# A change to a kernel

A Trainium2 kernel in raw Bass. Each change is traced through the code before it is run; then its result is given, and at the end why.

## The inputs

From the reference program:

~~~python
kernel_name = 'mk_rec_standalone_d1_rec_r8_a6d737'
_drawn_inputs = setup_inputs
def setup_inputs(seed: int=0):
    np.random.seed(seed)
    _w = jnp.asarray
    def _rec_inputs():
        import jax
        import jax.numpy as jnp
        _rk = jax.random.key(seed)
        r_x = -0.000112629 + 1.00026 * jax.random.normal(jax.random.fold_in(_rk, 1), (1024, 50, 300), jnp.float32)
        r_label_embedding = -1.64977e-06 + 0.999867 * jax.random.normal(jax.random.fold_in(_rk, 2), (1024, 200, 300), jnp.float32)
        return (r_x, r_label_embedding)
    r_x, r_label_embedding = _rec_inputs()
    def _L0_rec_setup():
        import jax, jax.numpy as jnp
        import numpy as np
        E, U, C, T, N, B, K = (300, 300, 4, 8, 50, 512, 200)
        P = E * (E - 1) // 2
        PAD = jnp.float32(-2 ** 32 + 1)
        def _attn_pool(x, mask, w_a, b_a, w_b):
            score = jnp.exp((x @ w_a + b_a) @ w_b)
            score = jnp.where(mask == 0, PAD, score)
            p = jax.nn.softmax(score, axis=1)
            return jnp.einsum('bne,bn->be', x, p[..., 0])
        key = jax.random.key(seed)
        ks = jax.random.split(key, 20)
        s = 0.02
        return {'x': jax.random.normal(ks[0], (B, N, E), jnp.float32), 'label_embedding': jax.random.normal(ks[1], (B, K, U), jnp.float32), 'w1': jax.random.normal(ks[2], (E, T), jnp.float32) * s, 'b1': jnp.zeros((T,), jnp.float32), 'w2': jax.random.normal(ks[3], (T, 1), jnp.float32) * s, 'w3': jax.random.normal(ks[4], (E, T), jnp.float32) * s, 'b3': jnp.zeros((T,), jnp.float32), 'w4': jax.random.normal(ks[5], (T, 1), jnp.float32) * s, 'w5': jax.random.normal(ks[6], (2 * E, E), jnp.float32) * s, 'b5': jnp.zeros((E,), jnp.float32), 'w6': jax.random.normal(ks[7], (E, E), jnp.float32) * s, 'b6': jnp.zeros((E,), jnp.float32), 'w7': jax.random.normal(ks[8], (P, E), jnp.float32) * s, 'b7': jnp.zeros((E,), jnp.float32), 'w8': jax.random.normal(ks[9], (2 * E, U), jnp.float32) * s, 'b8': jnp.zeros((U,), jnp.float32), 'v': jax.random.uniform(ks[10], (E, C), jnp.float32)}
    _L0_rec_all = _L0_rec_setup()
    _L0_rec_in = {k: v for k, v in _L0_rec_all.items() if k in ('w1', 'b1', 'w2', 'w3', 'b3', 'w4', 'w5', 'b5', 'w6', 'b6', 'w7', 'b7', 'w8', 'b8', 'v')}
    del _L0_rec_all
    return {'r_x': r_x, 'r_label_embedding': r_label_embedding, 'L0_rec_w1': _L0_rec_in['w1'], 'L0_rec_b1': _L0_rec_in['b1'], 'L0_rec_w2': _L0_rec_in['w2'], 'L0_rec_w3': _L0_rec_in['w3'], 'L0_rec_b3': _L0_rec_in['b3'], 'L0_rec_w4': _L0_rec_in['w4'], 'L0_rec_w5': _L0_rec_in['w5'], 'L0_rec_b5': _L0_rec_in['b5'], 'L0_rec_w6': _L0_rec_in['w6'], 'L0_rec_b6': _L0_rec_in['b6'], 'L0_rec_w7': _L0_rec_in['w7'], 'L0_rec_b7': _L0_rec_in['b7'], 'L0_rec_w8': _L0_rec_in['w8'], 'L0_rec_b8': _L0_rec_in['b8'], 'L0_rec_v': _L0_rec_in['v']}
def setup_inputs(seed=0):
    import zlib
    import numpy as np
    out = dict(_drawn_inputs(seed))
    spreads = {'L0_rec_b1': (0.0, 0.8),
     'L0_rec_b3': (0.0, 0.8),
     'L0_rec_b5': (0.0, 0.1),
     'L0_rec_b6': (0.0, 0.1),
     'L0_rec_b7': (0.0, 0.1),
     'L0_rec_b8': (0.0, 0.1)}
    factors = {'L0_rec_w1': 8.0, 'L0_rec_w2': 8.0, 'L0_rec_w3': 8.0, 'L0_rec_w4': 8.0}
    for name, (base, spread) in spreads.items():
        noise = np.random.default_rng([zlib.crc32(name.encode()), seed]).standard_normal(out[name].shape)
        drawn = base * np.exp(spread * noise) if base else spread * noise
        out[name] = jnp.asarray(drawn.astype(out[name].dtype))
    for name, factor in factors.items():
        out[name] = (out[name] * factor).astype(out[name].dtype)
    return out
~~~

## The kernel

This version passes the check below. Parts that the changes do not touch are left out, as marked.

~~~python
from contextlib import ExitStack
import concourse.bass as bass
from concourse import mybir
F32 = mybir.dt.float32
U32 = mybir.dt.uint32
BF16 = mybir.dt.bfloat16
F32R = mybir.dt.float32r
ALU = mybir.AluOpType
ACT = mybir.ActivationFunctionType
AX = mybir.AxisListType
P = 128
PAD = float(-2 ** 32 + 1)
def rec_kernel(nc, x, label, w1, b1, w2, w3, b3, w4, w5, b5, w6, b6, w7, b7, w8, b8, v, out):
    B, N, E = x.shape
    K = label.shape[1]
    HID = w1.shape[1]
    VC = v.shape[1]
    PAIRS = E * (E - 1) // 2
    NBT = B // P
    CHUNKS = [(c * P, min(P, E - c * P)) for c in range((E + P - 1) // P)]
    NCH = len(CHUNKS)
    UB = P // 2
    T = N // 2
    NS = B // UB
    XSLOTS = 3
    XPRE, XBODY, XLOOPS = 4, 6, 2
    XPOST = NS - XPRE - XBODY * XLOOPS
    MAX_AT, NORM_AT = 3, 12
    EXP_AT, OUT_AT = 3, 11
    ACT_STEPS = (13, 24)
    FOLD_AT = 13
    PE_STEPS = (3, 7)
    HALVES = ((0, (T + 1) // 2), ((T + 1) // 2, T))
    DG, AG = 4, 2
    DGS, AGS = -(-T // DG), -(-T // AG)
    assert DGS % 2 == 1 and AGS % 2 == 1 and XBODY % 6 == 0 and XPRE % 2 == 0
    KB = 13
    BLK = P * KB
    NBLK = (PAIRS + BLK - 1) // BLK
    LASTP = (PAIRS - (NBLK - 1) * BLK) // KB
    assert LASTP * KB == PAIRS - (NBLK - 1) * BLK
    TB = 3
    BODY = 2 * TB
    LOOPS = (NBLK - 1) // BODY
    REST = NBLK - BODY * LOOPS
    assert NBLK % 2 == 1 and NBLK % TB == 0 and REST % 2 == 1
    GROUPS = [(0, 3), (3, 3), (6, 2)]
    NB = max(n for _, n in GROUPS)
    WC = 4
    SPLIT = (3, 2, 1)
    PAIRS_BY = 11
    OUT8_BY = 6
    KNEXT = 10
    LR = 10
    LC = K // LR
    LSLOTS = 5
# ... lines 57 to 59 left out
    with ctx:
        def sb(name, shape, dt=F32):
            return ctx.enter_context(nc.sbuf_tensor(name, shape, dt))
        def sem(name):
            return ctx.enter_context(nc.semaphore(name))
# ... lines 65 to 67 left out
        xslot = [stream[:, 0:T * E], stream[:, T * E:2 * T * E], w7ring[:, 0:T * E]]
        xslot = [a.rearrange("p (t e) -> p t e", e=E) for a in xslot]
# ... lines 70 to 75 left out
        def take(cols, end):
            at[0] += cols
            assert at[0] <= end
            return cross[:, at[0] - cols:at[0]]
        def weights_half(h, end):
            n = HALVES[h][1] - HALVES[h][0]
            return take(n * P, end).rearrange("p (t h b) -> p t h b", t=n, h=2)
# ... lines 83 to 92 left out
        w5sb = take(2 * NCH * E, 2 * NB * BLK).rearrange("p (c e) -> p c e", e=E)
        ubc = take(2 * (E + 1), 2 * NB * BLK).rearrange("p (h e) -> p h e", h=2)
        onehot = take(UB, 2 * NB * BLK)
        cT = [sb(f"cT{k}", [P, NB * P]) for k in range(TB)]
        cHL = [sb(f"cHL{k}", [P, 2, NB * P], F32R) for k in range(TB)]
        wHL = [sb(f"wHL{k}", [P, 2, WC * E], F32R) for k in range(2)]
        score = sb("score", [P, NB, K])
# ... lines 100 to 104 left out
        w6nat, w6T = setup[:, 0:NCH * E], setup[:, NCH * E:2 * NCH * E]
        w5T = setup[:, 0:2 * NCH * E].rearrange("p (h c e) -> p h c e", h=2, c=NCH)
        w6nat, w6T = (a.rearrange("p (c e) -> p c e", e=E) for a in (w6nat, w6T))
        w8a = h_all[:, 0:NCH, :]
        w68 = h_all[:, NCH:2 * NCH, :]
        bcol = sb("bcol", [P, 2, NCH])
        gcol = sb("gcol", [P, NBLK, KB])
        ident = sb("ident", [P, P])
        ones = sb("ones", [P, P])
        brow = sb("brow", [P, E])
        B_OUT, B5, B8, B7 = range(4)
# ... lines 116 to 120 left out
        small = sb("small", [P, XSLOTS, 2, 3 * T + 8])
        w1T = flat[0:HID, 0:3, :].rearrange("p a e -> p (a e)")[:, 0:2 * (E + 1)].rearrange(
            "p (h e) -> p h e", h=2)
        vT = products[0:VC].rearrange("p a b e -> p (a b e)")[:, 0:2 * E].bitcast(F32)
        w2sb = sb("w2sb", [HID, 2])
        gflat = nc.dram_tensor("g_flat", [1, PAIRS], F32, kind="Internal").ap()
        dots = [small[:, k, :, 0:T] for k in range(XSLOTS)]
        expo = [small[:, k, :, T:2 * T] for k in range(XSLOTS)]
        prob = [small[:, k, :, 2 * T:3 * T] for k in range(XSLOTS)]
        maxi = [small[:, k, :, 3 * T:3 * T + 1] for k in range(XSLOTS)]
# ... lines 131 to 136 left out
        bank = [ctx.enter_context(nc.psum_tensor(f"bank{k}", [P, 512], F32)) for k in range(8)]
        acc = bank[0:NB]
        turned = bank[3:3 + TB]
        side = bank[6:8]
        absolutes = bank[2:6]
        small_in = sem("small_in")
        w_in = sem("w_in")
        consts = sem("consts")
        vconsts = sem("vconsts")
        set_mm = sem("set_mm")
        set_ev = sem("set_ev")
        g_stored = sem("g_stored")
        g_in = sem("g_in")
        x_in = [sem(f"x_in{k}") for k in range(XSLOTS)]
        half_used = sem("half_used")
        dots_done = sem("dots_done")
        abs_done = sem("abs_done")
        exp_done = sem("exp_done")
        max_done = sem("max_done")
        prob_raw = sem("prob_raw")
        prob_done = sem("prob_done")
        weights_done = sem("weights_done")
        pool_out = sem("pool_out")
        fold_mm = sem("fold_mm")
        fold_ev = sem("fold_ev")
# ... lines 162 to 181 left out
        STEPS = (1, 2)
        CH_BT = sum(STEPS)
        SMALL_LOADS = 3 * 2 + 2 + 2
        W_LOADS = 5 * 2 + 3 + 2 * NCH
        FOLD = 6 * NCH + 1
        def at_tile(t, m):
            return t[:, m, :] if isinstance(m, int) else t[:, bass.ds(m, 1), :].rearrange("p o e -> p (o e)")
# ... lines 189 to 194 left out
            def __init__(self, i, k):
                self.i, self.k = i, k
                self.n = i * XBODY + k
                self.slot, self.half = k % XSLOTS, k % 2
                self.m = i * (XBODY // 2) + k // 2
                self.landed = (i * (XBODY // XSLOTS) + (k // XSLOTS + 1)) * 16
                self.first = isinstance(i, int) and k == 0
                self.second = isinstance(i, int) and k == 1
            def prev(self, d):
                return Tile(self.i, self.k - d)
        def chain_under(tile):
            if tile.half:
                return [(tile.m, 0, 0)]
            return [] if tile.first else [(tile.prev(1).m, 1, step) for step in range(STEPS[1])]
        def pooling_tiles(eng):
            for k in range(XPRE):
                yield Tile(0, k)
            with eng.Fori(0, XLOOPS) as i:
                for k in range(XPRE, XPRE + XBODY):
                    yield Tile(i, k)
            for k in range(NS - XPOST, NS):
                yield Tile(0, k)
        def split_chunk(g, k):
            return k // WC if k // WC < SPLIT[g] else None
# ... lines 219 to 221 left out
        def _(sp):
            def rows_in(dst, src, s):
                full = E // P
                sp.dma_start(dst[:, 0:full, :], src[0:full * P, :].rearrange("(c p) n -> p c n", p=P)).then_inc(s, 16)
                sp.dma_start(dst[0:E - full * P, full, :], src[full * P:E, :]).then_inc(s, 16)
# ... lines 227 to 239 left out
            for k, b in ((B5, b5), (B8, b8), (B7, b7)):
                sp.dma_start(brow[32 * k:32 * k + 1, :], row(b)).then_inc(w_in, 16)
            for k, b in enumerate((b5, b6)):
                for c, (o, n) in enumerate(CHUNKS):
                    sp.dma_start(bcol[0:n, k, c:c + 1], col(b)[o:o + n, :],
                                 allow_slow_non_contiguous=True).then_inc(w_in, 16)
            for n in range(1, XSLOTS):
                sp.dma_start(xslot[n], x_v[n]).then_inc(x_in[n], 16)
            sp.wait_ge(set_ev, 5 + NCH)
            share = -(-(E - 1) // (NS - XSLOTS))
            for n in range(XSLOTS, NS):
                sp.wait_ge(half_used, 2 * (n - XSLOTS + 1))
                sp.dma_start(xslot[n % XSLOTS], x_v[n]).then_inc(x_in[n % XSLOTS], 16)
                for i in range((n - XSLOTS) * share, min((n - XSLOTS + 1) * share, E - 1)):
                    sp.dma_start(gflat[:, row_start[i]:row_start[i + 1]],
                                 gram[i % P:i % P + 1, i // P, i + 1:E]).then_inc(g_stored, 16)
            sp.wait_ge(g_stored, 16 * (E - 1))
            sp.wait_ge(consts, 1)
            full = (NBLK - 1) * BLK
            sp.dma_start(gcol[:, 0:NBLK - 1, :],
                         gflat[:, 0:full].rearrange("o (n p k) -> p (o n) k", p=P, k=KB)).then_inc(g_in, 16)
            sp.dma_start(gcol[0:LASTP, NBLK - 1, :],
                         gflat[:, full:PAIRS].rearrange("o (p k) -> (o p) k", k=KB)).then_inc(g_in, 16)
# ... lines 263 to 277 left out
            def step(ins):
                ki[0] += 1
                ins.then_inc(consts, 1)
                pool.wait_ge(consts, ki[0])
# ... lines 282 to 306 left out
        def _(pe):
            pe.wait_ge(consts, 6)
            pe.wait_ge(small_in, 16 * SMALL_LOADS)
            for hd in range(2):
                for c, (o, n) in enumerate(CHUNKS):
                    mm = pe.transpose(bank[2 + hd][0:HID, o:o + n], w1nat[0:n, hd, c, :], ident[0:n, 0:n])
                mm.then_inc(set_mm, 1)
            for c, (o, n) in enumerate(CHUNKS):
                mm = pe.transpose(bank[4][0:VC, o:o + n], vnat[0:n, c, :], ident[0:n, 0:n])
            mm.then_inc(set_mm, 1)
            pe.wait_ge(set_ev, 3)
            pe.wait_ge(vconsts, 3)
            for hd in range(2):
                pe.matmul(bank[6 + hd][:, 0:E + 1], w2bc[:, hd, :], w1T[:, hd, :],
                          start=True, stop=True).then_inc(set_mm, 1)
            for c, (o, n) in enumerate(CHUNKS):
                pe.matmul(bank[2 + c][0:n, 0:E], vT[:, o:o + n], vT, start=True, stop=True).then_inc(set_mm, 1)
            def tturn(dst, src):
                for c, (o, n) in enumerate(CHUNKS):
                    mm = pe.transpose(dst[0:n, c * P:(c + 1) * P], src[:, o:o + n], ident[:])
                return mm
            def spread_row(dst, k):
                o = 32 * k
                return pe.matmul(dst[:, 0:E], ones[o:o + 1, :], brow[o:o + 1, :], start=True, stop=False)
            def rows_mm(dst, lhs, rhs, bias, nlhs):
                mm = spread_row(dst, bias)
                for q in range(nlhs):
                    n = CHUNKS[q % NCH][1]
                    mm = pe.matmul(dst[:, 0:E], lhs(q)[0:n, :], rhs[0:n, q, :], start=False, stop=(q == nlhs - 1))
                return mm
            def chain(m, s, step):
                if step == 0:
                    pe.wait_ge(pool_out, m * 2 + s + 1)
                pe.wait_ge(chain_ev, m * CH_BT + s + step)
                dst = side[step % 2]
                if step == 0:
                    mm = tturn(dst, flat[:, s, :])
                else:
                    pools = lambda q: turnT[:, q % NCH, q // NCH, :]
                    rows_mm(dst, pools, w5sb, B5, 2 * NCH)
                    mm = rows_mm(side[0], pools, w568, B_OUT, 2 * NCH)
                mm.then_inc(chain_mm, 1)
            pe.wait_ge(w_in, 16 * W_LOADS)
            pe.wait_ge(set_ev, 5 + NCH)
            fold = bank[0:2] + bank[6:8]
            steps = iter(range(FOLD))
            def fold_step(made):
                j = next(steps)
                if max(made, j - len(fold) + 1) > 0:
                    pe.wait_ge(fold_ev, max(made, j - len(fold) + 1))
                return fold[j % len(fold)]
            for c, (o, n) in enumerate(CHUNKS):
                dst = fold_step(0)
                for q, (oq, nq) in enumerate(CHUNKS):
                    mm = pe.transpose(dst[0:n, oq:oq + nq], w6nat[0:nq, q, o:o + n], ident[0:nq, 0:nq])
                mm.then_inc(fold_mm, 1)
            for q, (oq, nq) in enumerate(CHUNKS):
                dst = fold_step(NCH)
                for c, (o, n) in enumerate(CHUNKS):
                    mm = pe.matmul(dst[0:nq, 0:E], w6T[0:n, c, oq:oq + nq], w8a[0:n, c, :],
                                   start=(c == 0), stop=(c == NCH - 1))
                mm.then_inc(fold_mm, 1)
            for hd in range(2):
                for c, (o, n) in enumerate(CHUNKS):
                    dst = fold_step(0)
                    for q, (oq, nq) in enumerate(CHUNKS):
                        mm = pe.transpose(dst[0:n, oq:oq + nq], w5sb[0:nq, hd * NCH + q, o:o + n],
                                          ident[0:nq, 0:nq])
                    mm.then_inc(fold_mm, 1)
            for hd in range(2):
                for q, (oq, nq) in enumerate(CHUNKS):
                    dst = fold_step(4 * NCH)
                    for c, (o, n) in enumerate(CHUNKS):
                        mm = pe.matmul(dst[0:nq, 0:E], w5T[0:n, hd, c, oq:oq + nq], w68[0:n, c, :],
                                       start=(c == 0), stop=(c == NCH - 1))
                    mm.then_inc(fold_mm, 1)
            dst = fold_step(2 * NCH)
            pe.matmul(dst[0:1, 0:E], ones[32 * B8:32 * B8 + 1, 0:1], brow[32 * B8:32 * B8 + 1, :],
                      start=True, stop=False)
            for k, w in ((0, w68), (1, w8a)):
                for c, (o, n) in enumerate(CHUNKS):
                    mm = pe.matmul(dst[0:1, 0:E], bcol[0:n, k, c:c + 1], w[0:n, c, :], start=False,
                                   stop=(k == 1 and c == NCH - 1))
            mm.then_inc(fold_mm, 1)
            pe.wait_ge(fold_ev, FOLD)
            for tile in pooling_tiles(pe):
                steps = chain_under(tile)
                if not tile.first and not tile.second:
                    pe.wait_ge(pool_out, tile.n - 1)
                for h, (t0, t1) in enumerate(HALVES):
                    pe.wait_ge(weights_done, tile.n * 2 + (h + 1))
                    for t in range(t0, t1):
# ... lines 399 to 401 left out
                            chain(*steps.pop(0))
                    mm.then_inc(half_used, 1)
                assert not steps
            for step in range(STEPS[1]):
                chain(NBT - 1, 1, step)
            loads = [0, 0]
            for g, (b0, nb) in enumerate(GROUPS):
                blk0, tile0 = g * NBLK, g * NBLK * KB
                def turn(blk, k):
                    if k == 0:
                        pe.wait_ge(c_ready, blk[0] + (blk0 + blk[1] + 1))
                    q = (tile0 + blk[1] * KB + k) % TB
                    for b in range(nb):
                        mm = pe.transpose(turned[q][:, b * P:(b + 1) * P],
                                          cblk[(blk0 + blk[1]) % 2][:, b, k:BLK:KB], ident[:])
                    mm.then_inc(turned_done, 1)
                def contract(blk, i, k, landed, np_):
                    slot, q = (blk0 + blk) % 2, (tile0 + blk * KB + k) % TB
                    last = blk == NBLK - 1 and k == KB - 1
# ... lines 421 to 460 left out
                def tile_step(i, blk, k, landed, np_):
                    ahead = blk * KB + k + 2
                    if not isinstance(i, int) or ahead < NBLK * KB:
                        turn((i * BODY, ahead // KB), ahead % KB)
                    contract(blk, i, k, landed, np_)
# ... lines 466 to 491 left out
        def _(act):
            def cp(dst, src):
                return nc.scalar.activation(dst, src, ACT.Copy)
            def absolute(tile, t):
                grp, r = t // AG, t % AG
                if r == 0 and not (tile.first and grp < 2):
                    act.wait_ge(abs_done, tile.n * AGS + (grp - 1))
                ins = nc.scalar.activation(absolutes[(tile.half + grp) % 2 * AG + r][:, 0:E],
                                           xslot[tile.slot][:, t, :], ACT.Abs,
                                           accum_out=absum[:, tile.slot, t:t + 1])
                if r == AG - 1 or t == T - 1:
                    ins.then_inc(abs_done, 1)
            def exps(tile):
                act.wait_ge(dots_done, (tile.n + 1) * (2 * DGS))
                for hd in range(2):
                    ins = nc.scalar.activation(expo[tile.slot][:, hd, :], dots[tile.slot][:, hd, :], ACT.Exp,
                                               bias=ubc[:, hd, E:E + 1])
                ins.then_inc(exp_done, 1)
            def softexp(tile):
                k = tile.slot
                act.wait_ge(max_done, tile.n + 1)
                for hd in range(2):
                    ins = nc.scalar.activation(prob[k][:, hd, :], expo[k][:, hd, :], ACT.Exp,
                                               bias=nmax[k][:, hd, :], accum_out=part[k][:, hd, :])
                ins.then_inc(prob_raw, 1)
            def turned_out(dst3, src):
                cp(dst3[:, 0:NCH - 1], src[:, 0:(NCH - 1) * P].rearrange("p (c b) -> p c b", b=P))
                n = CHUNKS[-1][1]
                return cp(dst3[0:n, NCH - 1], src[0:n, (NCH - 1) * P:NCH * P])
            def pools_turned(src, s):
                for c, (_, n) in enumerate(CHUNKS):
                    ins = cp(turnT[0:n, c, :, s * UB:(s + 1) * UB],
                             src[0:n, c * P:(c + 1) * P].rearrange("p (h b) -> p h b", h=2))
                return ins
            def chain_out(m, s, step):
                act.wait_ge(chain_mm, m * CH_BT + (s + step + 1))
                src = side[step % 2]
                if step == 0:
                    ins = pools_turned(src, s)
                else:
                    cp(at_tile(h_all, m), src[:, 0:E])
                    ins = cp(at_tile(out8, m), side[0][:, 0:E])
                ins.then_inc(chain_ev, 1)
            def pools_out(m, s):
                act.wait_ge(half_used, m * 4 + (2 * s + 2))
                cp(flat[:, s, :], bank[s][:, 0:E]).then_inc(pool_out, 1)
            def fold_outs():
                fold = bank[0:2] + bank[6:8]
                places = [w6T[0:n, c, :] for c, (_, n) in enumerate(CHUNKS)]
                places += [w68[0:n, c, :] for c, (_, n) in enumerate(CHUNKS)]
                places += [w5T[0:n, hd, c, :] for hd in range(2) for c, (_, n) in enumerate(CHUNKS)]
                places += [w568[0:n, hd * NCH + c, :] for hd in range(2) for c, (_, n) in enumerate(CHUNKS)]
                places += [brow[32 * B_OUT:32 * B_OUT + 1, :]]
                for j, place in enumerate(places):
                    act.wait_ge(fold_mm, j + 1)
                    cp(place, fold[j % len(fold)][0:place.shape[0], 0:E]).then_inc(fold_ev, 1)
                    yield
            full = (NBLK - 1) * BLK
            w7_v = w7[0:full, :].rearrange("(n p k) e -> n p (k e)", p=P, k=KB)
            w7_last = w7[full:PAIRS, :].rearrange("(p k) e -> p (k e)", k=KB)
            def load(slot, blk):
                act.dma_start(w7blk[slot], w7_v[blk] if isinstance(blk, int) else
                              w7_v[bass.ds(blk, 1)].rearrange("o p c -> (o p) c")).then_inc(w7_in[slot], 16)
            def load_last(slot):
                cut = LASTP // 16 * 16
                act.dma_start(w7blk[slot][0:cut], w7_last[0:cut]).then_inc(w7_in[slot], 16)
                act.dma_start(w7blk[slot][cut:LASTP], w7_last[cut:LASTP]).then_inc(w7_in[slot], 16)
            act.wait_ge(set_ev, 5 + NCH)
            fold_out = fold_outs()
            for tile in pooling_tiles(act):
                before = [] if tile.first else [tile.prev(1)]
                chains = chain_under(before[0]) if before else []
                if before:
                    exps(before[0])
                act.wait_ge(x_in[tile.slot], tile.landed)
                for t in range(T):
                    absolute(tile, t)
                    if tile.first and t >= FOLD_AT or tile.second and EXP_AT < t <= EXP_AT + FOLD - (T - FOLD_AT):
                        next(fold_out)
                    if t == EXP_AT and before:
                        softexp(before[0])
                    if t == OUT_AT and before and not before[0].first:
                        pools_out(tile.prev(2).m, tile.half)
                    if t in ACT_STEPS and chains:
                        chain_out(*chains.pop(0))
                assert not chains
            exps(Tile(0, NS - 1))
            softexp(Tile(0, NS - 1))
            pools_out(NBT - 1, 0)
            load(0, 0)
            for step in chain_under(Tile(0, NS - 1)):
                chain_out(*step)
            pools_out(NBT - 1, 1)
            for step in range(STEPS[1]):
                chain_out(NBT - 1, 1, step)
            act.wait_ge(g_in, 32)
            loads = [0, 0]
            for g, (b0, nb) in enumerate(GROUPS):
                blk0, tile0, used = g * NBLK, g * NBLK * KB, g * (NBLK - 1)
                s0, s1 = blk0 % 2, (blk0 + 1) % 2
                def scaled(tiles, blk, k, gblk, np_):
                    act.wait_ge(turned_done, tiles + (tile0 + blk * KB + k + 1))
                    q = (tile0 + blk * KB + k) % TB
                    dst = cT[q] if split_chunk(g, k) is None else cHL[q][:, 0]
                    nc.scalar.activation(dst[0:np_, 0:nb * P], turned[q][0:np_, 0:nb * P], ACT.Copy,
                                         scale=gblk[0:np_, k:k + 1]).then_inc(cT_done, 1)
                def w7_high(i, blk, chunk, landed, np_=P):
                    c = chunks0[g] + blk * SPLIT[g] + chunk
                    if chunk == 0:
                        act.wait_ge(w7_in[(blk0 + blk) % 2], landed)
                    if c > 0:
                        act.wait_ge(split_used, i * (BODY * SPLIT[g]) + c)
                    nc.scalar.activation(wHL[c % 2][0:np_, 0, :],
                                         w7blk[(blk0 + blk) % 2][0:np_, chunk * WC * E:(chunk + 1) * WC * E],
                                         ACT.Copy).then_inc(wH_done, 1)
                def w7_highs(i, blk, k, landed, np_=P, np_next=P):
                    if k % WC == 1 and k // WC + 1 < SPLIT[g]:
                        w7_high(i, blk, k // WC + 1, None, np_)
                    if k == KNEXT and landed is not None:
                        w7_high(i, blk + 1, 0, landed, np_next)
# ... lines 612 to 649 left out
        def _(dve):
            nc.vector.memset(ones[:], 1.0).then_inc(vconsts, 1)
            nc.vector.memset(padv[:], PAD).then_inc(vconsts, 1)
            dve.wait_ge(small_in, 16 * SMALL_LOADS)
            nc.vector.tensor_copy(w2bc, w2sb[:].unsqueeze(2).to_broadcast([HID, 2, P])).then_inc(vconsts, 1)
            for hd in range(2):
                dve.wait_ge(set_mm, hd + 1)
                nc.vector.tensor_copy(w1T[:, hd, 0:E], bank[2 + hd][0:HID, 0:E]).then_inc(set_ev, 1)
            dve.wait_ge(set_mm, 3)
            nc.vector.tensor_copy(vT, bank[4][0:VC, 0:E]).then_inc(set_ev, 1)
            for hd in range(2):
                dve.wait_ge(set_mm, 4 + hd)
                nc.vector.tensor_copy(ubc[:, hd, :], bank[6 + hd][:, 0:E + 1]).then_inc(set_ev, 1)
            for c, (o, n) in enumerate(CHUNKS):
                dve.wait_ge(set_mm, 6 + c)
                nc.vector.tensor_copy(gram[0:n, c, :], bank[2 + c][0:n, 0:E]).then_inc(set_ev, 1)
            dve.wait_ge(set_ev, 5 + NCH)
            SWAP = [q ^ 1 for q in range(32)]
            def score_row(tile, q):
                hd, t = q // T, q % T
                grp, r = hd * DGS + t // DG, t % DG
                if r == 0 and not (tile.first and grp < 2):
                    dve.wait_ge(dots_done, tile.n * (2 * DGS) + (grp - 1))
                ins = nc.vector.scalar_tensor_tensor(
                    out=products[:, grp % 2, r, :], in0=xslot[tile.slot][:, t, :], scalar=1.0,
                    in1=ubc[:, hd, 0:E], op0=ALU.mult, op1=ALU.mult,
                    accum_out=dots[tile.slot][:, hd, t:t + 1])
                if r == DG - 1 or t == T - 1:
                    ins.then_inc(dots_done, 1)
            LINKS = 8
            def linked(ins, n, j):
                ins.then_inc(link, 1)
                dve.wait_ge(link, n * LINKS + j)
            def carry():
                nc.vector.memset(tick[:], 0.0)
            def maxima(n, k):
                dve.wait_ge(exp_done, n + 1)
                dve.wait_ge(abs_done, (n + 1) * AGS)
                linked(nc.vector.tensor_scalar(masked[:, k, :], absum[:, k, :], 0.0, None, ALU.is_equal), n, 1)
                carry()
                for hd in range(2):
                    ins = nc.vector.copy_predicated(expo[k][:, hd, :], masked[:, k, :].bitcast(U32),
                                                    padv[:].to_broadcast([P, T]))
                linked(ins, n, 2)
                linked(nc.vector.tensor_reduce(maxi[k], expo[k], AX.X, ALU.max), n, 3)
                carry()
                linked(nc.vector.stream_shuffle(maxo[k], maxi[k], SWAP), n, 4)
                linked(nc.vector.tensor_tensor(maxi[k], maxi[k], maxo[k], ALU.max), n, 5)
                nc.vector.tensor_scalar(nmax[k], maxi[k], -1.0, None, ALU.mult).then_inc(max_done, 1)
            def normalise(n, k):
                dve.wait_ge(prob_raw, n + 1)
                carry()
                linked(nc.vector.stream_shuffle(parto[k], part[k], SWAP), n, 6)
                linked(nc.vector.tensor_tensor(total[k], part[k], parto[k], ALU.add), n, 7)
                linked(nc.vector.reciprocal(recip[k], total[k]), n, 8)
                nc.vector.tensor_tensor(prob[k], prob[k], recip[k].to_broadcast([P, 2, T]),
                                        ALU.mult).then_inc(prob_done, 1)
            for tile in pooling_tiles(dve):
                dve.wait_ge(x_in[tile.slot], tile.landed)
                for q in range(2 * T):
                    score_row(tile, q)
                    if not tile.first and q == MAX_AT:
                        maxima(tile.prev(1).n, tile.prev(1).slot)
# ... lines 713 to 716 left out
            def label_row(m, j, q):
                c, r = q // LR, q % LR
                row_in = lslot[c % LSLOTS][:, r, :]
                if r == 0:
                    dve.wait_ge(l_in[c % LSLOTS], m * (16 * LC // LSLOTS) + 16 * (c // LSLOTS + 1))
                ins = nc.vector.scalar_tensor_tensor(
                    out=row_in, in0=row_in, scalar=1.0, in1=out8[:, m, :], op0=ALU.mult, op1=ALU.mult,
                    accum_out=score[:, j, q:q + 1])
                if r == LR - 1:
                    ins.then_inc(l_used, 1)
            def rows_of(blk):
                lo, hi = blk * BLK, min((blk + 1) * BLK, PAIRS)
                return [(i, max(lo, row_start[i]), min(hi, row_start[i + 1])) for i in range(E - 1)
                        if max(lo, row_start[i]) < min(hi, row_start[i + 1])]
# ... lines 731 to 748 left out
            def w7_low(g, blk, chunk, np_):
                c = chunks0[g] + blk * SPLIT[g] + chunk
                dve.wait_ge(wH_done, c + 1)
                wb = wHL[c % 2]
                nc.vector.tensor_tensor(wb[0:np_, 1, :],
                                        w7blk[(g * NBLK + blk) % 2][0:np_, chunk * WC * E:(chunk + 1) * WC * E],
                                        wb[0:np_, 0, :].bitcast(F32), ALU.subtract).then_inc(wL_done, 1)
            def cross_low(g, blk, k, np_):
                nb = GROUPS[g][1]
                t = g * NBLK * KB + blk * KB + k
                dve.wait_ge(cT_done, t + 1)
                nc.vector.scalar_tensor_tensor(
                    out=cHL[t % TB][0:np_, 1, 0:nb * P], in0=turned[t % TB][0:np_, 0:nb * P],
                    scalar=gcol[0:np_, blk, k:k + 1], in1=cHL[t % TB][0:np_, 0, 0:nb * P].bitcast(F32),
                    op0=ALU.mult, op1=ALU.subtract).then_inc(cL_done, 1)
# ... lines 764 to 769 left out
            def load_of(g, blk):
                nb = GROUPS[g][1]
                pairs = sum(min(nb * (60 + (z - a) / 2), 60 + nb * (z - a))
                            for _, a, z in rows_of((blk + 1) % NBLK))
                if g + 1 == len(GROUPS) and blk + 1 == NBLK:
                    pairs = 0
                return SPLIT[g] * (60 + WC * E) + SPLIT[g] * WC * (120 + nb * P) + pairs
# ... lines 777 to 825 left out
_ORDER = ["r_x", "r_label_embedding"] + ["L0_rec_" + n for n in
          ("w1", "b1", "w2", "w3", "b3", "w4", "w5", "b5", "w6", "b6", "w7", "b7", "w8", "b8", "v")]
def kernel(**inputs):
# ... lines 829 to 833 left out
    for name in _ORDER:
        a = np.ascontiguousarray(inputs[name])
        arrays[f"in_{name}"] = a
        args.append(nc.dram_tensor(f"in_{name}", a.shape, mybir.dt.from_np(a.dtype), kind="ExternalInput").ap())
    users, labels = inputs["r_label_embedding"].shape[:2]
    args.append(nc.dram_tensor("scores", (users, labels), F32, kind="ExternalOutput").ap())
# ... lines 840 to 843 left out
~~~

## The check

Each version is built for the chip and then run in the instruction-level simulator with its race detector on. The run must end, and the outputs must be finite and agree with the reference within bounds. A version can fail by a data race, a semaphore race, a deadlock, NaN or inf, wrong values, a read of memory that it has not written, or a refusal by the build. The simulator fills memory that was never written with NaN and refuses most reads of bytes that still belong to an earlier tile.

## Change 1, to the kernel above

~~~diff
--- before.py
+++ after.py
@@ -27,13 +27,16 @@
     XPOST = NS - XPRE - XBODY * XLOOPS
     MAX_AT, NORM_AT = 3, 12
     EXP_AT, OUT_AT = 3, 11
-    ACT_STEPS = (13, 24)
+    TURN_AT, LATE_AT = 18, 4
     FOLD_AT = 13
     PE_STEPS = (3, 7)
+    TPE = 4
+    TDV = T - TPE
+    TURNED_AT = (6, 8, 10, 12)
     HALVES = ((0, (T + 1) // 2), ((T + 1) // 2, T))
-    DG, AG = 4, 2
-    DGS, AGS = -(-T // DG), -(-T // AG)
-    assert DGS % 2 == 1 and AGS % 2 == 1 and XBODY % 6 == 0 and XPRE % 2 == 0
+    DG, AG = 4, 1
+    DGS, AGS = -(-TDV // DG), -(-T // AG)
+    assert TPE % 2 == 0 and AGS % 2 == 1 and XBODY % 6 == 0 and XPRE % 2 == 0
     KB = 13
     BLK = P * KB
     NBLK = (PAIRS + BLK - 1) // BLK
@@ -93,6 +96,8 @@
         w5sb = take(2 * NCH * E, 2 * NB * BLK).rearrange("p (c e) -> p c e", e=E)
         ubc = take(2 * (E + 1), 2 * NB * BLK).rearrange("p (h e) -> p h e", h=2)
         onehot = take(UB, 2 * NB * BLK)
+        rowT = take(2 * NCH * P, 2 * NB * BLK).rearrange("p (k c) -> p k c", k=2)
+        ucol = take(2 * NCH, 2 * NB * BLK)
         cT = [sb(f"cT{k}", [P, NB * P]) for k in range(TB)]
         cHL = [sb(f"cHL{k}", [P, 2, NB * P], F32R) for k in range(TB)]
         wHL = [sb(f"wHL{k}", [P, 2, WC * E], F32R) for k in range(2)]
@@ -124,7 +129,7 @@
         vT = products[0:VC].rearrange("p a b e -> p (a b e)")[:, 0:2 * E].bitcast(F32)
         w2sb = sb("w2sb", [HID, 2])
         gflat = nc.dram_tensor("g_flat", [1, PAIRS], F32, kind="Internal").ap()
-        dots = [small[:, k, :, 0:T] for k in range(XSLOTS)]
+        dots = [small[:, k, :, 0:TDV] for k in range(XSLOTS)]
         expo = [small[:, k, :, T:2 * T] for k in range(XSLOTS)]
         prob = [small[:, k, :, 2 * T:3 * T] for k in range(XSLOTS)]
         maxi = [small[:, k, :, 3 * T:3 * T + 1] for k in range(XSLOTS)]
@@ -138,7 +143,9 @@
         acc = bank[0:NB]
         turned = bank[3:3 + TB]
         side = bank[6:8]
-        absolutes = bank[2:6]
+        absolutes = bank[2:4]
+        turning = bank[4:6]
+        SCORES = NCH * P
         small_in = sem("small_in")
         w_in = sem("w_in")
         consts = sem("consts")
@@ -151,6 +158,9 @@
         half_used = sem("half_used")
         dots_done = sem("dots_done")
         abs_done = sem("abs_done")
+        row_turned = sem("row_turned")
+        rowT_out = sem("rowT_out")
+        row_scored = sem("row_scored")
         exp_done = sem("exp_done")
         max_done = sem("max_done")
         prob_raw = sem("prob_raw")
@@ -245,7 +255,7 @@
                                  allow_slow_non_contiguous=True).then_inc(w_in, 16)
             for n in range(1, XSLOTS):
                 sp.dma_start(xslot[n], x_v[n]).then_inc(x_in[n], 16)
-            sp.wait_ge(set_ev, 5 + NCH)
+            sp.wait_ge(set_ev, 7 + NCH)
             share = -(-(E - 1) // (NS - XSLOTS))
             for n in range(XSLOTS, NS):
                 sp.wait_ge(half_used, 2 * (n - XSLOTS + 1))
@@ -321,6 +331,11 @@
                           start=True, stop=True).then_inc(set_mm, 1)
             for c, (o, n) in enumerate(CHUNKS):
                 pe.matmul(bank[2 + c][0:n, 0:E], vT[:, o:o + n], vT, start=True, stop=True).then_inc(set_mm, 1)
+            for c, (o, n) in enumerate(CHUNKS):
+                for hd in range(2):
+                    mm = pe.matmul(bank[5][0:n, 2 * c + hd:2 * c + hd + 1], w1T[:, hd, o:o + n],
+                                   w2sb[:, hd:hd + 1], start=True, stop=True)
+            mm.then_inc(set_mm, 1)
             def tturn(dst, src):
                 for c, (o, n) in enumerate(CHUNKS):
                     mm = pe.transpose(dst[0:n, c * P:(c + 1) * P], src[:, o:o + n], ident[:])
@@ -346,50 +361,69 @@
                     rows_mm(dst, pools, w5sb, B5, 2 * NCH)
                     mm = rows_mm(side[0], pools, w568, B_OUT, 2 * NCH)
                 mm.then_inc(chain_mm, 1)
-            pe.wait_ge(w_in, 16 * W_LOADS)
-            pe.wait_ge(set_ev, 5 + NCH)
-            fold = bank[0:2] + bank[6:8]
-            steps = iter(range(FOLD))
-            def fold_step(made):
-                j = next(steps)
-                if max(made, j - len(fold) + 1) > 0:
-                    pe.wait_ge(fold_ev, max(made, j - len(fold) + 1))
-                return fold[j % len(fold)]
-            for c, (o, n) in enumerate(CHUNKS):
-                dst = fold_step(0)
-                for q, (oq, nq) in enumerate(CHUNKS):
-                    mm = pe.transpose(dst[0:n, oq:oq + nq], w6nat[0:nq, q, o:o + n], ident[0:nq, 0:nq])
-                mm.then_inc(fold_mm, 1)
-            for q, (oq, nq) in enumerate(CHUNKS):
-                dst = fold_step(NCH)
-                for c, (o, n) in enumerate(CHUNKS):
-                    mm = pe.matmul(dst[0:nq, 0:E], w6T[0:n, c, oq:oq + nq], w8a[0:n, c, :],
-                                   start=(c == 0), stop=(c == NCH - 1))
-                mm.then_inc(fold_mm, 1)
-            for hd in range(2):
+            def fold_weights():
+                pe.wait_ge(w_in, 16 * W_LOADS)
+                fold = bank[0:2] + bank[6:8]
+                steps = iter(range(FOLD))
+                def fold_step(made):
+                    j = next(steps)
+                    if max(made, j - len(fold) + 1) > 0:
+                        pe.wait_ge(fold_ev, max(made, j - len(fold) + 1))
+                    return fold[j % len(fold)]
                 for c, (o, n) in enumerate(CHUNKS):
                     dst = fold_step(0)
                     for q, (oq, nq) in enumerate(CHUNKS):
-                        mm = pe.transpose(dst[0:n, oq:oq + nq], w5sb[0:nq, hd * NCH + q, o:o + n],
-                                          ident[0:nq, 0:nq])
+                        mm = pe.transpose(dst[0:n, oq:oq + nq], w6nat[0:nq, q, o:o + n], ident[0:nq, 0:nq])
                     mm.then_inc(fold_mm, 1)
-            for hd in range(2):
                 for q, (oq, nq) in enumerate(CHUNKS):
-                    dst = fold_step(4 * NCH)
+                    dst = fold_step(NCH)
                     for c, (o, n) in enumerate(CHUNKS):
-                        mm = pe.matmul(dst[0:nq, 0:E], w5T[0:n, hd, c, oq:oq + nq], w68[0:n, c, :],
+                        mm = pe.matmul(dst[0:nq, 0:E], w6T[0:n, c, oq:oq + nq], w8a[0:n, c, :],
                                        start=(c == 0), stop=(c == NCH - 1))
                     mm.then_inc(fold_mm, 1)
-            dst = fold_step(2 * NCH)
-            pe.matmul(dst[0:1, 0:E], ones[32 * B8:32 * B8 + 1, 0:1], brow[32 * B8:32 * B8 + 1, :],
-                      start=True, stop=False)
-            for k, w in ((0, w68), (1, w8a)):
-                for c, (o, n) in enumerate(CHUNKS):
-                    mm = pe.matmul(dst[0:1, 0:E], bcol[0:n, k, c:c + 1], w[0:n, c, :], start=False,
-                                   stop=(k == 1 and c == NCH - 1))
-            mm.then_inc(fold_mm, 1)
-            pe.wait_ge(fold_ev, FOLD)
-            for tile in pooling_tiles(pe):
+                for hd in range(2):
+                    for c, (o, n) in enumerate(CHUNKS):
+                        dst = fold_step(0)
+                        for q, (oq, nq) in enumerate(CHUNKS):
+                            mm = pe.transpose(dst[0:n, oq:oq + nq], w5sb[0:nq, hd * NCH + q, o:o + n],
+                                              ident[0:nq, 0:nq])
+                        mm.then_inc(fold_mm, 1)
+                for hd in range(2):
+                    for q, (oq, nq) in enumerate(CHUNKS):
+                        dst = fold_step(4 * NCH)
+                        for c, (o, n) in enumerate(CHUNKS):
+                            mm = pe.matmul(dst[0:nq, 0:E], w5T[0:n, hd, c, oq:oq + nq], w68[0:n, c, :],
+                                           start=(c == 0), stop=(c == NCH - 1))
+                        mm.then_inc(fold_mm, 1)
+                dst = fold_step(2 * NCH)
+                pe.matmul(dst[0:1, 0:E], ones[32 * B8:32 * B8 + 1, 0:1], brow[32 * B8:32 * B8 + 1, :],
+                          start=True, stop=False)
+                for k, w in ((0, w68), (1, w8a)):
+                    for c, (o, n) in enumerate(CHUNKS):
+                        mm = pe.matmul(dst[0:1, 0:E], bcol[0:n, k, c:c + 1], w[0:n, c, :], start=False,
+                                       stop=(k == 1 and c == NCH - 1))
+                mm.then_inc(fold_mm, 1)
+                pe.wait_ge(fold_ev, FOLD)
+            def score_rows(tile):
+                n = tile.n * TPE
+                pe.wait_ge(x_in[tile.slot], tile.landed)
+                if not (tile.first or tile.second):
+                    pe.wait_ge(exp_done, tile.n - 1)
+                for r in range(TPE + 1):
+                    if r < TPE:
+                        if not (tile.first and r < 2):
+                            pe.wait_ge(rowT_out, n + (r - 1))
+                        mm = tturn(turning[r % 2], xslot[tile.slot][:, TDV + r, :])
+                        mm.then_inc(row_turned, 1)
+                    if r:
+                        pe.wait_ge(rowT_out, n + r)
+                        o = SCORES + 2 * (r - 1)
+                        for c, (_, w) in enumerate(CHUNKS):
+                            mm = pe.matmul(turning[tile.half][:, o:o + 2],
+                                           rowT[0:w, (r - 1) % 2, c * P:(c + 1) * P],
+                                           ucol[0:w, 2 * c:2 * c + 2], start=(c == 0), stop=(c == NCH - 1))
+                        mm.then_inc(row_scored, 1)
+            def pool_rows(tile):
                 steps = chain_under(tile)
                 if not tile.first and not tile.second:
                     pe.wait_ge(pool_out, tile.n - 1)
@@ -402,6 +436,14 @@
                             chain(*steps.pop(0))
                     mm.then_inc(half_used, 1)
                 assert not steps
+            pe.wait_ge(set_ev, 7 + NCH)
+            for tile in pooling_tiles(pe):
+                score_rows(tile)
+                if tile.first:
+                    fold_weights()
+                else:
+                    pool_rows(tile.prev(1))
+            pool_rows(Tile(0, NS - 1))
             for step in range(STEPS[1]):
                 chain(NBT - 1, 1, step)
             loads = [0, 0]
@@ -501,10 +543,23 @@
                                            accum_out=absum[:, tile.slot, t:t + 1])
                 if r == AG - 1 or t == T - 1:
                     ins.then_inc(abs_done, 1)
+            def turned_row(tile, r):
+                n = tile.n * TPE
+                act.wait_ge(row_turned, n + (r + 1))
+                if not (tile.first and r < 2):
+                    act.wait_ge(row_scored, n + (r - 1))
+                full, w = (NCH - 1) * P, CHUNKS[-1][1]
+                cp(rowT[:, r % 2, 0:full], turning[r % 2][:, 0:full])
+                cp(rowT[0:w, r % 2, full:], turning[r % 2][0:w, full:NCH * P]).then_inc(rowT_out, 1)
             def exps(tile):
+                act.wait_ge(row_scored, (tile.n + 1) * TPE)
+                of_pe = turning[tile.half][:, SCORES:SCORES + 2 * TPE].rearrange("p (t h) -> p h t", h=2)
+                for hd in range(2):
+                    nc.scalar.activation(expo[tile.slot][:, hd, TDV:T], of_pe[:, hd], ACT.Exp,
+                                         bias=ubc[:, hd, E:E + 1])
                 act.wait_ge(dots_done, (tile.n + 1) * (2 * DGS))
                 for hd in range(2):
-                    ins = nc.scalar.activation(expo[tile.slot][:, hd, :], dots[tile.slot][:, hd, :], ACT.Exp,
+                    ins = nc.scalar.activation(expo[tile.slot][:, hd, 0:TDV], dots[tile.slot][:, hd, :], ACT.Exp,
                                                bias=ubc[:, hd, E:E + 1])
                 ins.then_inc(exp_done, 1)
             def softexp(tile):
@@ -556,11 +611,12 @@
                 cut = LASTP // 16 * 16
                 act.dma_start(w7blk[slot][0:cut], w7_last[0:cut]).then_inc(w7_in[slot], 16)
                 act.dma_start(w7blk[slot][cut:LASTP], w7_last[cut:LASTP]).then_inc(w7_in[slot], 16)
-            act.wait_ge(set_ev, 5 + NCH)
+            act.wait_ge(set_ev, 7 + NCH)
             fold_out = fold_outs()
             for tile in pooling_tiles(act):
                 before = [] if tile.first else [tile.prev(1)]
                 chains = chain_under(before[0]) if before else []
+                late = chain_under(tile.prev(2))[1:] if before and not before[0].first else []
                 if before:
                     exps(before[0])
                 act.wait_ge(x_in[tile.slot], tile.landed)
@@ -570,13 +626,17 @@
                         next(fold_out)
                     if t == EXP_AT and before:
                         softexp(before[0])
+                    if t == LATE_AT and late:
+                        chain_out(*late[0])
+                    if t in TURNED_AT:
+                        turned_row(tile, TURNED_AT.index(t))
                     if t == OUT_AT and before and not before[0].first:
                         pools_out(tile.prev(2).m, tile.half)
-                    if t in ACT_STEPS and chains:
-                        chain_out(*chains.pop(0))
-                assert not chains
+                    if t == TURN_AT and chains:
+                        chain_out(*chains[0])
             exps(Tile(0, NS - 1))
             softexp(Tile(0, NS - 1))
+            chain_out(NBT - 2, 1, 1)
             pools_out(NBT - 1, 0)
             load(0, 0)
             for step in chain_under(Tile(0, NS - 1)):
@@ -663,10 +723,14 @@
             for c, (o, n) in enumerate(CHUNKS):
                 dve.wait_ge(set_mm, 6 + c)
                 nc.vector.tensor_copy(gram[0:n, c, :], bank[2 + c][0:n, 0:E]).then_inc(set_ev, 1)
-            dve.wait_ge(set_ev, 5 + NCH)
+            dve.wait_ge(set_mm, 6 + NCH)
+            full, n = 2 * (NCH - 1), CHUNKS[-1][1]
+            nc.vector.tensor_copy(ucol[:, 0:full], bank[5][:, 0:full]).then_inc(set_ev, 1)
+            nc.vector.tensor_copy(ucol[0:n, full:], bank[5][0:n, full:2 * NCH]).then_inc(set_ev, 1)
+            dve.wait_ge(set_ev, 7 + NCH)
             SWAP = [q ^ 1 for q in range(32)]
             def score_row(tile, q):
-                hd, t = q // T, q % T
+                hd, t = q // TDV, q % TDV
                 grp, r = hd * DGS + t // DG, t % DG
                 if r == 0 and not (tile.first and grp < 2):
                     dve.wait_ge(dots_done, tile.n * (2 * DGS) + (grp - 1))
@@ -674,7 +738,7 @@
                     out=products[:, grp % 2, r, :], in0=xslot[tile.slot][:, t, :], scalar=1.0,
                     in1=ubc[:, hd, 0:E], op0=ALU.mult, op1=ALU.mult,
                     accum_out=dots[tile.slot][:, hd, t:t + 1])
-                if r == DG - 1 or t == T - 1:
+                if r == DG - 1 or t == TDV - 1:
                     ins.then_inc(dots_done, 1)
             LINKS = 8
             def linked(ins, n, j):
@@ -706,7 +770,7 @@
                                         ALU.mult).then_inc(prob_done, 1)
             for tile in pooling_tiles(dve):
                 dve.wait_ge(x_in[tile.slot], tile.landed)
-                for q in range(2 * T):
+                for q in range(2 * TDV):
                     score_row(tile, q)
                     if not tile.first and q == MAX_AT:
                         maxima(tile.prev(1).n, tile.prev(1).slot)
~~~

### Trace

1. The diff, hunk by hunk.
- Constants: `ACT_STEPS` goes; `TURN_AT, LATE_AT = 18, 4`, `TPE = 4`, `TDV = T - TPE`, `TURNED_AT = (6, 8, 10, 12)` arrive; `AG` becomes 1.
- `cross` gains `rowT` (768 columns) and `ucol` (6 columns).
- `dots` narrows to `TDV`; `absolutes` becomes banks 2-3, `turning` is banks 4-5, `SCORES = NCH * P`.
- Semaphores `row_turned`, `rowT_out`, `row_scored` are added.
- SP, PE, ACT and DVE wait for `set_ev` at `7 + NCH`.
- PE: `ucol` matmuls into bank 5; folding becomes `fold_weights`; `score_rows` and `pool_rows` are made, with pooling one tile behind scoring.
- ACT: `turned_row`, a split `exps`, chain steps moved.
- DVE: two `ucol` copies, `score_row` over `TDV` rows.

2. Constants. E=300, NCH=3, N=50, so T=25 and TDV=21. DGS=ceil(21/4)=6 and AGS=25. NS=1024/64=16, so XPOST=16-4-12=0. The asserts hold: 4 and 4 are even, 25 is odd. DGS is now even, but `grp` runs 0 to 11 per tile, so tile n's group 0 lands on products slot 0 after the previous group 11 on slot 1. The wait `tile.n * (2 * DGS) + (grp - 1)` is 12n-1 for group 0, which covers the last use of slot 0. That closes.

3. Absolutes. With AG=1 the bank index is `(tile.half + grp) % 2`, banks 2 and 3. A tile has 25 groups: tile 0 ends at grp 24 on index 0 and tile 1 starts at index 1. The wait is 25n+grp-1, the group two back. This is consistent.

4. Setup counts. `set_mm` is 2 for the head transposes, 3 after v, 5 after `ubc`, 8 after gram, 9 after `ucol`. DVE waits for `6 + NCH` = 9. `set_ev` is 2+1+2+3=8, plus two copies=10=`7 + NCH`. Operands: `w1T[:, hd, o:o + n]` and `w2sb[:, hd:hd + 1]` both have HID partitions, and the single-column output lies in bank 5. Each matmul there is its own group and accumulates nothing, so repeated starts in one bank lose no sum; the Trainium skill's PSUM page says a start clears bits and not data. The copies read 128 rows for the first four columns and 44 rows for the last two, exactly what was written. `ucol` is sound.

5. Space in `cross`: 774 more columns against an end of 9984. The earlier `take` calls are partly in omitted lines, so the total cannot be formed. `take` asserts its bound. As for later reuse of these bytes by the pair blocks, the final `maxima` on DVE waits `exp_done` 16, which follows `row_scored` 64, so PE has then finished with `rowT`.

6. Tile 0 on PE. `score_rows` waits x slot 0. Row 0 is transposed into bank 4 and row 1 into bank 5. ACT copies row 0 at t=6 and row 1 at t=8, raising `rowT_out` to 1 and 2. PE waits `rowT_out` 1, scores row 0 into columns 384:386 of bank 4, then transposes row 2 into bank 4. Row 3 and its scoring follow, while ACT copies row 2 at t=10 and row 3 at t=12. Row 3's transpose waits `rowT_out` 2 and its copy waits `row_scored` 2. All four reach `row_scored` 4. Tile 0 therefore progresses.

7. Is bank 4 shared without order there? PE scores row 1 into bank 4 (`turning[tile.half]`, half 0) once `rowT_out` is 2. ACT copies row 2 from bank 4 once `row_turned` is 3 and `row_scored` is 1. Nothing makes that copy follow the scoring of row 1. ACT has two `absolute` steps, t=9 and t=10, in between, so the three small matmuls probably finish first. The bytes are disjoint and only the bank is common, but the PSUM page says same bank and quadrant at once is an error. This is a possible bank conflict, dependent on timing.

8. Where does folding now sit relative to the next tile's scoring? The PE loop is `score_rows(tile)`, then `if tile.first: fold_weights()`. So PE's order is score 0, fold, score 1, pool 0. `fold_weights` ends with `pe.wait_ge(fold_ev, FOLD)`, where FOLD=6*3+1=19. Before that wait PE emits no `row_turned` beyond 4.

9. Who raises `fold_ev`? ACT's `fold_outs`, one increment per `next(fold_out)`. `places` has 3+3+6+6+1=19 entries. In tile 0 they run at t=13 to 24, which is 12. In tile 1 the condition is `EXP_AT < t <= EXP_AT + FOLD - (T - FOLD_AT)`, 3 < t <= 10, so t=4 to 10, which is 7. The total is 19, but the last falls at t=10 of tile 1.

10. ACT in tile 1 by hand. It starts with `exps` of tile 0: `row_scored` 4 is met and `dots_done` 12 comes from DVE independently. At t=3 `softexp` waits `max_done` 1, which DVE supplies after q=3 of its tile 1. `late` and `chains` are empty. At t=4, 5, 6 the folds bring `fold_ev` to 15. Still at t=6, `if t in TURNED_AT` calls `turned_row(tile, 0)`, whose wait is `row_turned` >= 1*4+0+1 = 5.

11. Can `row_turned` reach 5? The fifth increment is the first transpose of `score_rows` for tile 1. PE reaches that only past `fold_ev` >= 19. Its last fold step, j=18, needs max(6, 15)=15, so PE may issue all 19 folds; the closing wait still demands 19. The sixteenth copy-out stands at t=7 on ACT, behind the blocked wait at t=6. The Trainium skill states that ScalarE's queue is strict FIFO, so the copy cannot overtake. PE waits for ACT and ACT waits for PE, with 15 and 4 as the final values. `fold_ev` has no other incrementer in the printed lines.

12. Could tile 0 have drained more folds? Its last t is 24 and 25-13=12 is exact. Both tiles 0 and 1 are unrolled, so `first` and `second` are true as assumed. No schedule avoids the cycle.

13. Later places, briefly. `exps` of tile n-1 reads bank `turning[half]` while PE may transpose tile n into the same bank, since PE waits only for `exp_done` of tile n-2. That is a second possible conflict, but PE never starts tile 1's scoring.

14. Weighing: the bank sharing of step 7 depends on timing and probably resolves without overlap. The cycle between `fold_ev` 19 and `row_turned` 5 is met on every schedule in tile 1. The forecast is a deadlock.

Verdict before the run: it deadlocks (chance of passing: 3 in 100).

### Result

The version failed with a data race.

~~~text
PsumBankConflict: PSUM bank conflict (core 0): Activation READ(bank4) and the earlier PE WRITE(bank4) both use PSUM bank 4, partitions 0-31, and nothing orders them: the earlier instruction is PE instruction #34 and engine Activation is only synchronized with PE instructions through #32.
Prior Instruction I-794 :  PE Matmult out=[dt.float32@bank4_set+386:[[512, 128], [1, 2]]] in=[dt.float32@cross_set+9764:[[9984, 128], [1, 2]], dt.float32@cross_set+9506:[[9984, 128], [1, 128]]] start_tensor_calc=False stop_tensor_calc=False tile_size=(128, 128) tile_position=(0, 0) 
Current Instruction I-6636 : ACT Activation wait:S[row_scored]>=1 out=[dt.float32@cross_set+8994:[[9984, 128], [1, 256]]] in=[dt.float32@bank4_set:[[512, 128], [1, 256]], 0, 1, 0] func=ActivationFunctionType.Copy 
~~~

## Trying a fix

Step 7 found it: bank4+386 is row 1's score, PE #34, and the Activation waiting for `row_scored` 1 copies row 2; ACT knows PE only through #32. Scores need the already copied bank. Steps 11 and 13's cycle and early reuse during `exps` are mended too.

~~~diff
--- before.py
+++ after.py
@@ -404,10 +404,9 @@
                                        stop=(k == 1 and c == NCH - 1))
                 mm.then_inc(fold_mm, 1)
-                pe.wait_ge(fold_ev, FOLD)
             def score_rows(tile):
                 n = tile.n * TPE
                 pe.wait_ge(x_in[tile.slot], tile.landed)
-                if not (tile.first or tile.second):
-                    pe.wait_ge(exp_done, tile.n - 1)
+                if not tile.first:
+                    pe.wait_ge(exp_done, tile.n)
                 for r in range(TPE + 1):
                     if r < TPE:
@@ -420,5 +419,5 @@
                         o = SCORES + 2 * (r - 1)
                         for c, (_, w) in enumerate(CHUNKS):
-                            mm = pe.matmul(turning[tile.half][:, o:o + 2],
+                            mm = pe.matmul(turning[(r - 1) % 2][:, o:o + 2],
                                            rowT[0:w, (r - 1) % 2, c * P:(c + 1) * P],
                                            ucol[0:w, 2 * c:2 * c + 2], start=(c == 0), stop=(c == NCH - 1))
@@ -443,4 +442,6 @@
                     fold_weights()
                 else:
+                    if tile.second:
+                        pe.wait_ge(fold_ev, FOLD)
                     pool_rows(tile.prev(1))
             pool_rows(Tile(0, NS - 1))
@@ -554,8 +555,9 @@
             def exps(tile):
                 act.wait_ge(row_scored, (tile.n + 1) * TPE)
-                of_pe = turning[tile.half][:, SCORES:SCORES + 2 * TPE].rearrange("p (t h) -> p h t", h=2)
-                for hd in range(2):
-                    nc.scalar.activation(expo[tile.slot][:, hd, TDV:T], of_pe[:, hd], ACT.Exp,
-                                         bias=ubc[:, hd, E:E + 1])
+                for b in range(2):
+                    of_pe = turning[b][:, SCORES:SCORES + 2 * TPE].rearrange("p (t h) -> p h t", h=2)
+                    for hd in range(2):
+                        nc.scalar.activation(expo[tile.slot][:, hd, TDV + b:T:2], of_pe[:, hd, b:TPE:2], ACT.Exp,
+                                             bias=ubc[:, hd, E:E + 1])
                 act.wait_ge(dots_done, (tile.n + 1) * (2 * DGS))
                 for hd in range(2):
~~~

Score r-1 now enters the bank whose copy `rowT_out` confirmed, while ACT may read only the other. `exp_done` at `tile.n` keeps the next transposes off both banks until `exps` has read them; it needs only earlier PE work. PE issues all 19 folds at `fold_ev` 15, then turns tile 1's rows, and waits for 19 before pooling into the fold banks. The left-out reuse of `cross` in the pair phase is the main remaining risk. Chance of passing: 80 in 100.

The patched version passed the check.

The run confirms the three mended places together; no run tested the deadlock hunk or the `exp_done` hunk alone, and the patched version was not run on a chip. The patch cures the conflict with the change kept. It gives up transposing tile n's rows while DVE still works on the dots of tile n-1. "it needs only earlier PE work" is false: `exps` also waits for `dots_done`, which DVE raises.

## Why change 1 failed

The check compares accesses of two engines by PSUM bank and partitions, so disjoint columns do not help. Before the change ACT alone wrote the `absolutes` banks during pooling, and PE wrote none of them.

The Trainium skill's PSUM page makes simultaneous access to one bank and quadrant a real collision, with wrong data possible. A run on a chip is harmed if the two overlap; the two `absolute` steps between make that unlikely but guarantee nothing (not run).

The trace in hindsight. Step 7 found the exact pair and said that nothing orders it. Step 14 then set it aside: "the bank sharing of step 7 depends on timing and probably resolves without overlap". That assumed the race detector needs an actual overlap. The check is for accesses that nothing orders, so two intervening `absolute` steps count for nothing, and the pair sits in tile 0, ahead of anything in tile 1. The semaphore counts already in step 7 sufficed.

The deadlock of steps 8 to 12 follows from the printed lines: 12+3=15 folds are out when ACT blocks at `row_turned` 5, and PE wants 19. It was not seen in a run, since the conflict ended the run first. The patched version lacks it, since PE waits for `FOLD` only after `score_rows` of tile 1.

Step 13's conflict also lies in the failing code. It was rightly called possible, though it too is unordered. The patched version orders it by waiting for `exp_done` at `tile.n` before the next transposes.

To carry over. When a change puts a result into spare columns of a PSUM bank that another engine also accesses, check every pair of accesses by the two engines to the same bank and quadrant, not only those to the same bytes. Each pair must be ordered one way or the other: the copy waits for the write, or the write waits for the copy. A pair ordered neither way fails the race check once the run reaches it, whatever the likely timing and whatever certain deadlock stands later.
